# A change to a kernel

A Trainium2 kernel in raw Bass. Each change is traced through the code before it is run; then its result is given, and at the end why.

## The inputs

From the reference program:

~~~python
kernel_name = 'mk_cond_seq_d2_seqx_r8_5b48ae'
~~~

The reference program's inputs, by name, type and shape:

~~~text
x: float32 [32, 128, 128]
cond_1024: float32 [32, 128]
mask_BxSxSx11_ik0: int32 [32, 128, 128, 11]
L0_cond_W_mod: float32 [128, 768]
L0_cond_b_mod: float32 [768]
L0_cond_W_qkv: float32 [128, 3072]
L0_cond_W_out: float32 [1024, 128]
L0_cond_b_out: float32 [128]
L0_cond_W1: float32 [128, 512]
L0_cond_b1: float32 [512]
L0_cond_W2: float32 [512, 128]
L0_cond_b2: float32 [128]
L1_cond_W_self: float32 [128, 256]
L1_cond_b_self: float32 [128]
L1_cond_w_bias: float32 [11]
L1_cond_b_bias: float32 []
L1_cond_Wq: float32 [2, 128, 128]
L1_cond_bq: float32 [2, 128]
L1_cond_Wk: float32 [2, 128, 128]
L1_cond_bk: float32 [2, 128]
L1_cond_Wout: float32 [2, 16, 8, 128]
L1_cond_bout: float32 [2, 128]
~~~

## The kernel

This version passes the check below. Parts that the changes do not touch are left out, as marked.

~~~python
import numpy as np
import concourse.bass as bass
from concourse import mybir
from contextlib import ExitStack
B, T, D = 32, 128, 128
PAIRS = B // 2
HEADS, DH = 16, 64
INNER = HEADS * DH
CHUNKS = INNER // 128
MLP = 512
MCH = MLP // 128
EPS = 1e-5
QSCALE = DH ** -0.5
NG = 20
L = 11
GH, GD = 16, 8
GSCALE = float(GD) ** -0.5
NEG = -9000000000000000.0
ROWS = 3
COLS = 6
F32 = mybir.dt.float32
F32R = mybir.dt.float32r
I32 = mybir.dt.int32
ALU = mybir.AluOpType
ACT = mybir.ActivationFunctionType
AX = mybir.AxisListType
# ... lines 27 to 29 left out
    def __init__(self, sync=None, gpsimd=None, tensor=None, scalar=None, vector=None, **parts):
        self.sync, self.gpsimd, self.tensor, self.scalar, self.vector = sync, gpsimd, tensor, scalar, vector
        self.parts = parts
class Step:
    def __init__(self, half, par):
        self.half, self.par, self.n = half, par, half * 2 + par
def zero_wait(eng, s, value):
    if not isinstance(value, int) or value > 0:
        eng.wait_ge(s, value)
KEPT = 11
def setup_phase(nc, g, a, ctx):
    def sb(name, shape, dt=F32):
        return ctx.enter_context(nc.sbuf_tensor(name, shape, dt))
    def sem(name):
        return ctx.enter_context(nc.semaphore(name))
# ... lines 45 to 54 left out
    rows = sb("rows_sb", [B, ROWS, 128])
    col_ps = g.bank[0][:, 0:5 * B].rearrange("p (j b) -> p j b", j=5)
    row_ps = g.bank[1][0:B, 0:256].rearrange("p (j f) -> p j f", j=2)
    SPLIT = 512
    PARTS = 3 * INNER // SPLIT
    ORDER = (0, 2, 1, 3, 4, 5)
# ... lines 61 to 75 left out
    COL_OF = (0, 1, 3, 4, 5)
    ROW_OF = 2
    def sync(sp):
# ... lines 79 to 96 left out
        assert len(kept) == KEPT
        for dst, src in kept:
            sp.dma_start(dst, src).then_inc(g.kept_loaded, 16)
    def gpsimd(pool):
        pool.memset(g.ident[:], 0.0).then_inc(ident_steps, 1)
        pool.wait_ge(ident_steps, 1)
        pool.affine_select(out=g.ident[:], in_=g.ident[:], compare_op=ALU.not_equal, fill=1.0, base=0,
                           pattern=[[-1, 128]], channel_multiplier=1).then_inc(ident_steps, 1)
        small = [(b2T[:], a["b2T"]),
                 (b_gate[:], a["b_mod"][ROW_OF * 128:ROW_OF * 128 + 128].partition_broadcast(B)),
                 (b_out[:], a["b_out"].partition_broadcast(B))]
        for dst, src in small:
            pool.dma_start(dst, src).then_inc(small_loaded, 16)
    def store_rows(pool):
        pool.wait_ge(g.row_steps, ROWS)
        pool.dma_start(g.rows_d, rows[:]).then_inc(rows_stored, 16)
        pool.wait_ge(rows_stored, 16)
    def scalar(act):
        act.wait_ge(cond_loaded, 16)
        act.activation(sigT[:], cT[:], ACT.Exp, scale=-1.0).then_inc(sig_exp, 1)
        for n in ORDER:
            act.wait_ge(wqkv_loaded[n], 16)
            cols = slice(n * SPLIT, (n + 1) * SPLIT)
            act.activation(g.wq_hi[:, cols], w_raw[:, cols], ACT.Copy,
                           scale=QSCALE if n < 2 else 1.0).then_inc(hi_ready, 1)
        act.wait_ge(w1_loaded, 16)
        act.activation(g.w1_hi[:], w1_raw[:], ACT.Copy).then_inc(hi_ready, 1)
    def make_silu(dve):
        dve.wait_ge(sig_exp, 1)
        dve.tensor_scalar(sigT[:], sigT[:], 1.0, None, ALU.add).then_inc(silu_steps, 1)
        dve.wait_ge(silu_steps, 1)
        dve.reciprocal(siluT[:], sigT[:]).then_inc(silu_steps, 1)
        dve.wait_ge(silu_steps, 2)
        dve.tensor_tensor(siluT[:], siluT[:], cT[:], ALU.mult).then_inc(silu_steps, 1)
    def save_columns(dve):
        dve.wait_ge(cols_ready, 1)
        dve.wait_ge(b_modT_loaded, 16)
        for n, j in enumerate(COL_OF):
            last = dve.tensor_scalar(g.modT[:, :, n], col_ps[:, n, :], b_modT[:, j:j + 1],
                                     float(n in (1, 3)), ALU.add, ALU.add)
        last.then_inc(cols_saved, 1)
        dve.wait_ge(cols_saved, 1)
    def save_rows(dve):
        dve.wait_ge(small_loaded, 16 * 3)
        dve.tensor_scalar(g.modT[:, :, 5], g.modT[:, :, 4], b2T[:], None, ALU.mult)
        dve.wait_ge(rows_ready, 1)
        dve.tensor_tensor(rows[:, 0, :], row_ps[:, 0, :], b_gate[:], ALU.add).then_inc(g.row_steps, 1)
        dve.tensor_copy(rows[:, 2, :], row_ps[:, 1, :]).then_inc(g.row_steps, 1)
        dve.wait_ge(g.row_steps, 2)
        dve.tensor_tensor(rows[:, 1, :], rows[:, 0, :], b_out[:], ALU.mult).then_inc(g.row_steps, 1)
    def split(dve, k):
        n = ORDER[k]
        cols = slice(n * SPLIT, (n + 1) * SPLIT)
        dve.wait_ge(hi_ready, k + 1)
        dve.scalar_tensor_tensor(out=g.wq_lo[:, cols], in0=w_raw[:, cols],
                                 scalar=QSCALE if n < 2 else 1.0,
                                 in1=g.wq_hi[:, cols].bitcast(F32),
                                 op0=ALU.mult, op1=ALU.subtract).then_inc(g.split_ready, 1)
    def split_w1(dve):
        dve.wait_ge(hi_ready, PARTS + 1)
        dve.tensor_tensor(g.w1_lo[:], w1_raw[:], g.w1_hi[:].bitcast(F32), ALU.subtract).then_inc(g.split_ready, 1)
    def tensor(pe):
        pe.wait_ge(silu_steps, 3)
        pe.wait_ge(wmod_loaded, 16)
        for n, j in enumerate(COL_OF):
            last = pe.matmul(col_ps[:, n, :], w_mod[:, j, :], siluT[:], start=True, stop=True)
        last.then_inc(cols_ready, 1)
        pe.matmul(row_ps[:, 0, :], siluT[:], w_mod[:, ROW_OF, :], start=True, stop=True)
        pe.wait_ge(wself_loaded, 16)
        pe.matmul(row_ps[:, 1, :], cT[:], g.w_self[:, 1, :], start=True, stop=True).then_inc(rows_ready, 1)
        pe.wait_ge(ident_steps, 2)
# ... lines 168 to 170 left out
def attention_phase(nc, g, ctx, setup, ffn, graph):
    def sb(name, shape, dt=F32):
        return ctx.enter_context(nc.sbuf_tensor(name, shape, dt))
    def sem(name):
        return ctx.enter_context(nc.semaphore(name))
# ... lines 176 to 197 left out
    x1 = sb("x1", [128, 2, D])
    s_ps = [g.bank[n][:].rearrange("p (e j k) -> p e j k", e=2, j=4) for n in range(2)]
    t_ps = [g.bank[2][:, 512 * n:512 * n + 512] for n in range(2)]
    proj_ps = [g.bank[3][:, 512 * n:512 * n + 512] for n in range(2)]
    x_loaded = sem("x_loaded")
    residual_loaded = sem("residual_loaded")
# ... lines 204 to 223 left out
    TASKS = 14
    def in_body(i, k):
        if i < 0:
            return k not in V1 + (OUT,)
        if i == PAIRS:
            return k == OUT
        return k in V1 or (i > 0 if k == OUT else i < PAIRS - 1)
    def task_count(i, k):
        if not isinstance(i, int):
            return (i - 1) * (TASKS // 2) + task_count(1, k)
        done = [(j, t) for j in range(-1, i + 1) for t in range(k % 2, TASKS, 2) if in_body(j, t)]
        return sum(1 for task in done if task <= (i, k))
    def wait_saved(eng, i, k):
        eng.wait_ge(proj_saved[k % 2], task_count(i, k))
    def wait_bank(eng, i, k):
        zero_wait(eng, proj_saved[k % 2], task_count(i, k) - 1)
    def more(i, k):
        return not isinstance(i, int) or 0 <= i + k < PAIRS
    def run_bodies(eng, body):
        body(0)
        with eng.Fori(1, PAIRS - 2) as i:
            body(i)
        body(PAIRS - 2)
        body(PAIRS - 1)
    def sync(sp):
        setup.sync(sp)
    def gpsimd(pool):
        def load_x(i):
            pool.dma_start(x_in[:], g.x_p[i]).then_inc(x_loaded, 16)
        def load_residual(i):
            for dst, src in ((x_gb, g.x_p[i]), (gate, g.rows_p[i][:, 0, :].partition_broadcast(128)),
                             (gate_b, g.rows_p[i][:, 1, :].partition_broadcast(128))):
                pool.dma_start(dst[:], src).then_inc(residual_loaded, 16)
        def add_bias(i):
            pool.wait_ge(residual_loaded, i * 48 + 48)
            pool.tensor_tensor(x_gb[:], x_gb[:], gate_b[:], ALU.add).then_inc(x_gb_ready, 1)
        def rstd_of(i):
            pool.wait_ge(ln_stats_made, i * 4 + 4)
            pool.tensor_tensor(rstd[:], meanvar[:, :, 1], ln_const[:, 0], ALU.add).then_inc(ln_var_eps, 1)
            pool.wait_ge(ln_var_eps, i + 1)
            pool.tensor_tensor(rstd[:], rstd[:], ln_const[:, 1], ALU.pow).then_inc(ln_rstd_made, 1)
# ... lines 265 to 293 left out
    def tensor(pe):
        def turn_x(i):
            pe.wait_ge(xhat_ready, i * 2 + 4)
            wait_bank(pe, i, XT)
            for b in range(2):
                last = pe.transpose(proj_ps[0][:, b * T:b * T + T], xhat[:, b, :], g.ident[:])
            last.then_inc(proj_full[0], 1)
        def project_qk(i, k):
            c = (QK0 + QK1).index(k)
            wait_bank(pe, i, k)
            for which in range(2):
                dst = proj_ps[k % 2][:, which * 256:which * 256 + 256]
                cols = slice(which * INNER + c * 128, which * INNER + c * 128 + 128)
                pe.matmul(dst, g.wq_hi[:, cols], xT_hi[:], start=True, stop=False)
                pe.matmul(dst, g.wq_hi[:, cols], xT_lo[:], start=False, stop=False)
                last = pe.matmul(dst, g.wq_lo[:, cols], xT_hi[:], start=False, stop=True)
            last.then_inc(proj_full[k % 2], 1)
        def project_v(i, k, half, b):
            wait_bank(pe, i, k)
            cols = slice(2 * INNER + half * 512, 2 * INNER + half * 512 + 512)
            toks = slice(b * T, b * T + T)
            dst = proj_ps[k % 2]
            pe.matmul(dst, xT_hi[:, toks], g.wq_hi[:, cols], start=True, stop=False)
            pe.matmul(dst, xT_hi[:, toks], g.wq_lo[:, cols], start=False, stop=False)
            pe.matmul(dst, xT_lo[:, toks], g.wq_hi[:, cols], start=False,
                      stop=True).then_inc(proj_full[k % 2], 1)
        def scores(i, unit, qk_body, qk_tasks):
            par, half, b = unit % 2, unit // 2 % 2, unit % 2
            for k in qk_tasks[2:]:
                wait_saved(pe, qk_body, k)
            zero_wait(pe, exp_done, i * 32 + (unit - 1) * 8)
            for j in range(4):
                for e in range(2):
# ... lines 327 to 331 left out
        def turn_p(i, unit, grp):
            par = unit % 2
            pe.wait_ge(p_ready, i * 8 + (2 * unit + grp + 1))
            pe.wait_ge(turn_saved[grp], i * 8 + (2 * unit + 1) if grp == 0 else i * 4 + (unit + 1))
            for m in range(4):
                last = pe.transpose(t_ps[grp][:, m * T:m * T + T], p[:, par, 4 * grp + m, :], g.ident[:])
            last.then_inc(turn_full[grp], 1)
        def probs_v(i, unit):
# ... lines 340 to 353 left out
        def project_out(i):
            wait_bank(pe, i, OUT)
            pe.wait_ge(turn_saved[0], i * 8 + 1)
            for b in range(2):
                for c in range(CHUNKS):
                    last = pe.matmul(proj_ps[1][:, b * D:b * D + D], oT[:, b, c, :], g.w_out[:, c, :],
                                     start=(c == 0), stop=(c == CHUNKS - 1))
            last.then_inc(proj_full[1], 1)
# ... lines 362 to 424 left out
        def save(i, k, dst):
            act.wait_ge(proj_full[k % 2], task_count(i, k))
            act.activation(dst, proj_ps[k % 2], ACT.Copy).then_inc(proj_saved[k % 2], 1)
        def save_qk(i, k):
            c = (QK0 + QK1).index(k)
            save(i, k, qk[:, c].rearrange("p w b t -> p (w b t)"))
        def save_v(i, k, half, b):
            save(i, k, v[:, b, half * 512:half * 512 + 512])
# ... lines 433 to 480 left out
        def ln_moments(i):
            dve.wait_ge(x_loaded, i * 16 + 16)
            for b in range(2):
                dve.bn_stats(stats[:, b, :], x_in[:, b, :]).then_inc(ln_stats_made, 1)
        def ln_aggregate():
            for b in range(2):
                dve.bn_aggr(meanvar[:, b, :], stats[:, b, :]).then_inc(ln_stats_made, 1)
        def ln_apply(i):
            dve.wait_ge(ln_rstd_made, i + 1)
            for b in range(2):
                dve.tensor_scalar(xhat[:, b, :], x_in[:, b, :], meanvar[:, b, 0:1], rstd[:, b:b + 1],
                                  ALU.subtract, ALU.mult).then_inc(xhat_ready, 1)
# ... lines 493 to 507 left out
        def row_max(i, unit):
            par = unit % 2
            dve.wait_ge(scores_ready, i * 4 + (unit + 1))
            dve.tensor_reduce(out=neg_max[:, par, :].rearrange("p (e j) -> p e j", e=2), in_=s_ps[par],
                              op=ALU.max, axis=AX.X, negate=True).then_inc(max_ready, 1)
# ... lines 513 to 522 left out
        def save_turned(i, unit, grp):
            dve.wait_ge(turn_full[grp], i * 8 + (2 * unit + 1) if grp == 0 else i * 4 + (unit + 1))
            dve.tensor_copy(pT[:, 4 * grp:4 * grp + 4, :].rearrange("p m t -> p (m t)"),
                            t_ps[grp]).then_inc(turn_saved[grp], 1)
        def save_oT(i, unit):
            half, b = unit // 2, unit % 2
            dve.wait_ge(turn_full[0], i * 8 + (2 * unit + 2))
            dve.tensor_copy(oT[:, b, 4 * half:4 * half + 4, :].rearrange("p c t -> p (c t)"),
                            t_ps[0]).then_inc(turn_saved[0], 1)
        def residual(i):
            flat = lambda t: t[:].rearrange("p b f -> p (b f)")
            dve.wait_ge(x_gb_ready, i)
            dve.wait_ge(proj_full[1], task_count(i, OUT))
            dve.tensor_tensor(flat(gated), proj_ps[1][:, 0:2 * D], flat(gate),
                              ALU.mult).then_inc(proj_saved[1], 1)
            wait_saved(dve, i, OUT)
            dve.tensor_tensor(flat(x1), flat(gated), flat(x_gb), ALU.add).then_inc(x1_ready, 1)
# ... lines 540 to 611 left out
def step_from(s, k):
    return Step(s.half + (s.par + k) // 2, (s.par + k) % 2)
def more(s, k):
    return not isinstance(s.n, int) or 0 <= s.n + k < PAIRS
def ffn_phase(nc, g, ctx, graph):
    def sb(name, shape, dt=F32):
        return ctx.enter_context(nc.sbuf_tensor(name, shape, dt))
    def sem(name):
        return ctx.enter_context(nc.semaphore(name))
    def sems(name):
        return [sem(f"{name}{n}") for n in range(2)]
# ... lines 623 to 637 left out
    gatedT = sb("f_gatedT", [128, 2, T])
    hid_ps = [g.bank[n][:].rearrange("p (c t) -> p c t", c=MCH) for n in range(2)]
    turn_ps = g.bank[2][:, 0:2 * T]
    back_ps = g.bank[2][:, 512:512 + 2 * D]
    out_ps = [g.bank[3][:, 512 * n:512 * n + 2 * T] for n in range(2)]
    x_loaded, res_loaded = sems("f_x_loaded"), sems("f_res_loaded")
    x2_stored = g.x2_stored
# ... lines 645 to 661 left out
    def run_bodies(eng, body, start_graph):
        for n in range(-1, 4):
            body(Step(n // 2, n % 2))
        with eng.Fori(2, PAIRS // 2 - 2) as r:
            body(Step(r, 0))
            body(Step(r, 1))
        for n in range(PAIRS - 4, PAIRS + 2):
            if n == PAIRS and start_graph:
                start_graph(eng)
            body(Step(n // 2, n % 2))
    def sync(sp):
        def load_x(s):
            sp.dma_start(x_in[:, s.par], g.x1_p[s.n]).then_inc(x_loaded[s.par], 16)
        def body(s):
            if more(s, 4):
                sp.wait_ge(xhat_ready, step_from(s, 2).n * 2 + 2)
                load_x(step_from(s, 4))
# ... lines 679 to 685 left out
        def load_res(s):
            pool.dma_start(x_res[:, s.par], g.x1_p[s.n]).then_inc(res_loaded[s.par], 16)
        def rstd_of(s):
            pool.wait_ge(meanvar_made, s.n * 2 + 2)
            pool.tensor_tensor(rstd[:], meanvar[:, :, 1], ln_const[:, 0], ALU.add).then_inc(var_eps, 1)
            pool.wait_ge(var_eps, s.n + 1)
            pool.tensor_tensor(rstd[:], rstd[:], ln_const[:, 1], ALU.pow).then_inc(rstd_made, 1)
        def store(s):
            pool.wait_ge(x2_ready, s.n + 1)
            pool.dma_start(g.x2_p[s.n], x2[:, s.par]).then_inc(x2_stored[s.par], 16)
        def body(s):
            if more(s, 2):
                rstd_of(step_from(s, 2))
            if more(s, -2):
                store(step_from(s, -2))
                if more(s, 0):
                    load_res(s)
# ... lines 703 to 713 left out
    def tensor(pe):
        def turn(s):
            pe.wait_ge(xhat_ready, s.n * 2 + 2)
            zero_wait(pe, modulated, s.n)
            for b in range(2):
                last = pe.transpose(turn_ps[:, b * T:b * T + T], xhat[:, b, :], g.ident[:])
            last.then_inc(turned, 1)
        def hidden(s, first):
            if first == 0:
                pe.wait_ge(xT_split, s.n * 2 + 2)
            for c in range(first, first + 2):
                dst, cols = hid_ps[s.par][:, c, :], slice(c * 128, c * 128 + 128)
                pe.matmul(dst, g.w1_hi[:, cols], xT_hi[:], start=True, stop=False)
                pe.matmul(dst, g.w1_hi[:, cols], xT_lo[:], start=False, stop=False)
                last = pe.matmul(dst, g.w1_lo[:, cols], xT_hi[:], start=False, stop=True)
            last.then_inc(hid_full, 1)
        def output(s):
            pe.wait_ge(gelu_done, s.n * 4 + 4)
            zero_wait(pe, gated, s.n - 1)
            for c in range(MCH):
                last = pe.matmul(out_ps[s.par], g.w2[:, c, :], hT[:, s.par, c, :],
                                 start=(c == 0), stop=(c == MCH - 1))
            last.then_inc(out_full, 1)
        def turn_back(s):
            pe.wait_ge(gated, s.n + 1)
            zero_wait(pe, x2_ready, s.n)
            for b in range(2):
                last = pe.transpose(back_ps[:, b * D:b * D + D], gatedT[:, b, :], g.ident[:])
            last.then_inc(turned_back, 1)
        def body(s):
# ... lines 744 to 753 left out
        def start_graph(pe):
            pe.wait_ge(gated, PAIRS - 1)
            graph.parts["turn_first"](pe)
        run_bodies(pe, body, start_graph)
    def scalar(act):
        def gelu(s, first):
            act.wait_ge(hid_full, s.n * 2 + (first // 2 + 1))
            for c in range(first, first + 2):
                act.activation(hT[:, s.par, c, :], hid_ps[s.par][:, c, :], ACT.Gelu,
                               bias=g.b1T[:, c:c + 1]).then_inc(gelu_done, 1)
        def modulate(s):
            act.wait_ge(mod_cols_ready, s.n + 1)
            act.wait_ge(turned, s.n + 1)
            zero_wait(act, xT_split, s.n * 2)
            for b in range(2):
                last = act.activation(xT[:, b, :], turn_ps[:, b * T:b * T + T], ACT.Identity,
                                      scale=mod_cols[:, s.par, b, 3:4], bias=mod_cols[:, s.par, b, 2:3])
            last.then_inc(modulated, 1)
        def gate(s):
            act.wait_ge(gate_cols_ready, s.n + 1)
            act.wait_ge(out_full, s.n + 1)
            zero_wait(act, turned_back, s.n)
            for b in range(2):
                last = act.activation(gatedT[:, b, :], out_ps[s.par][:, b * T:b * T + T], ACT.Identity,
                                      scale=gate_cols[:, s.par, b, 4:5], bias=gate_cols[:, s.par, b, 5:6])
            last.then_inc(gated, 1)
        def body(s):
            if more(s, 0):
                gelu(s, 0)
            if more(s, 1):
                modulate(step_from(s, 1))
            if more(s, 0):
                gelu(s, 2)
            if more(s, -1):
                gate(step_from(s, -1))
        run_bodies(act, body, graph.parts["save_first"])
    def vector(dve, first=False):
        def moments(s):
            dve.wait_ge(x_loaded[s.par], s.half * 16 + 16)
            for b in range(2):
                dve.bn_stats(stats[:, b, :], x_in[:, s.par, b, :]).then_inc(stats_made, 1)
            dve.wait_ge(stats_made, s.n * 2 + 2)
            dve.memset(stats_seen[:], 0.0)
            for b in range(2):
                dve.bn_aggr(meanvar[:, b, :], stats[:, b, :]).then_inc(meanvar_made, 1)
        def normalise(s):
            dve.wait_ge(rstd_made, s.n + 1)
            for b in range(2):
                dve.tensor_scalar(xhat[:, b, :], x_in[:, s.par, b, :], meanvar[:, b, 0:1], rstd[:, b:b + 1],
                                  ALU.subtract, ALU.mult).then_inc(xhat_ready, 1)
        def copy_cols(dst, s, ready):
            at = bass.ds(s.n * 2, 2) if not isinstance(s.n, int) else slice(2 * s.n, 2 * s.n + 2)
            dve.tensor_copy(dst[:, s.par], g.modT[:, at, :]).then_inc(ready, 1)
        def split(s):
            flat = xT[:].rearrange("p b t -> p (b t)")
            dve.wait_ge(modulated, s.n + 1)
            zero_wait(dve, hid_full, s.n * 2)
            dve.tensor_copy(xT_hi[:], flat).then_inc(xT_split, 1)
            dve.wait_ge(xT_split, s.n * 2 + 1)
            dve.tensor_tensor(xT_lo[:], flat, xT_hi[:].bitcast(F32), ALU.subtract).then_inc(xT_split, 1)
        def residual(s):
            flat = lambda t: t[:, s.par].rearrange("p b f -> p (b f)")
            dve.wait_ge(res_loaded[s.par], s.half * 16 + 16)
            zero_wait(dve, x2_stored[s.par], s.half * 16)
            dve.wait_ge(turned_back, s.n + 1)
            dve.tensor_tensor(flat(x2), back_ps, flat(x_res), ALU.add).then_inc(x2_ready, 1)
        def body(s):
            if more(s, 2):
                moments(step_from(s, 2))
            if more(s, 1):
                copy_cols(mod_cols, step_from(s, 1), mod_cols_ready)
            if more(s, -1):
                copy_cols(gate_cols, step_from(s, -1), gate_cols_ready)
            if more(s, -2):
                residual(step_from(s, -2))
            if more(s, 1):
                split(step_from(s, 1))
            if more(s, 2):
                normalise(step_from(s, 2))
        if first:
            body(Step(-1, 0))
            return
        run_bodies(dve, body, graph.parts["self_first"])
    return Programs(sync=sync, gpsimd=gpsimd, tensor=tensor, scalar=scalar, vector=vector,
                    rstd_first=lambda pool: gpsimd(pool, True), normalise_first=lambda dve: vector(dve, True))
def graph_phase(nc, g, ctx):
    def sb(name, shape, dt=F32):
        return ctx.enter_context(nc.sbuf_tensor(name, shape, dt))
    def sem(name):
        return ctx.enter_context(nc.semaphore(name))
    def sems(name):
        return [sem(f"{name}{n}") for n in range(2)]
    HC = 128 // NG
    KC = HC * NG
    GCH = -(-GH // HC)
    HM = GH * NG
    GW = GD + 1
    BM = 2 * NG
    x_in = sb("g_x_in", [128, 2, 2, D])
    x_res = sb("g_x_res", [128, 2, 2, D])
    q_row = sb("g_q_row", [128, 2, 2, D])
    a0_raw = sb("g_a0_raw", [128, 2, 2, NG * L], I32)
    ODD = 64
    EROWS = ODD + BM
    LP = (L + 1) // 2
    a1_raw = g.early[0:EROWS, 0:2 * T * L].bitcast(I32).rearrange("p (n c) -> p n c", n=2)
    a1_f = sb("g_a1_f", [EROWS, T * L])
    label_sum = sb("g_label_sum", [EROWS, LP, 2, BM])
    a0_f = sb("g_a0_f", [128, BM, L])
    a0_w = sb("g_a0_w", [128, BM, L])
    cond = sb("g_cond", [128, BM])
    label = sb("g_label", [128, BM])
    off = sb("g_off", [128, 2, BM])
    bias = sb("g_bias", [128, 2, 2, 2, NG])
    row_sum = sb("g_row_sum", [128, 2])
    nonzero = sb("g_nonzero", [128, 2])
    self_add = sb("g_self_add", [128, 2, D])
    self_nat = sb("g_self", [128, 2, D])
    self_b = sb("g_self_b", [128, 2, 2, D])
    b_gsum = sb("g_b_sum", [128, D])
    xT = sb("g_xT", [128, 2 * T])
    selfT = sb("g_selfT", [128, 2, T])
    q_bias = sb("g_q_bias", [128, 2])
    qT = sb("g_qT", [128, 2, 2, T])
    kT = sb("g_kT", [128, 2, 2, NG])
    kvT6 = sb("g_kvT6", [128, 2, HC, NG])
    k_block = sb("g_k_block", [128, 2, 2, 2, GH, NG])
    v_mask = sb("g_v_mask", [KC, GH, GD])
    v_block = sb("g_v_block", [KC, 2, 2, 2, GH, GW])
    w = sb("g_w", [128, 2, 2, GH, NG])
    w_max = sb("g_w_max", [128, 2, 2 * GH])
    wT = sb("g_wT", [KC, 2, GCH, T])
    r_sum = sb("g_r_sum", [128, 2, 2, GH])
    o = sb("g_o", [128, 2, 2, 2, GH * GD])
    o_sum = sb("g_o_sum", [128, 2, D])
    y = sb("g_y", [128, 2, 2, D])
    aff_ps = [g.bank[n][:].rearrange("p (d c) -> p d c", d=2)[:, :, 0:HM]
              .rearrange("p d (h m) -> p d h m", h=GH) for n in range(2)]
    out_ps = [g.bank[n][:, 0:2 * GH * GW].rearrange("p (d h v) -> p d h v", d=2, h=GH) for n in range(2)]
    wT_ps = [g.bank[2][:, 512 * n:512 * n + GCH * T] for n in range(2)]
    misc_ps = [g.bank[3][:, 512 * (1 - n):512 * (1 - n) + 512] for n in range(2)]
    x_loaded, res_loaded, q_row_loaded = sems("g_x_loaded"), sems("g_res_loaded"), sems("g_q_row_loaded")
    a0_loaded, a1_loaded = sems("g_a0_loaded"), sems("g_a1_loaded")
    y_stored = sems("g_y_stored")
    a0_cast = sem("g_a0_cast")
    a1_cast = sem("g_a1_cast")
    weighted = sem("g_weighted")
    adj_summed = sem("g_adj_summed")
    off_ready = sem("g_off_ready")
    bias_ready = sem("g_bias_ready")
    summed = sem("g_summed")
    nonzero_ready = sem("g_nonzero_ready")
    self_add_ready = sem("g_self_add_ready")
    self_b_ready = sem("g_self_b_ready")
    kv6_ready = sem("g_kv6_ready")
    misc_full = sems("g_misc_full")
    misc_saved = sems("g_misc_saved")
    k_block_ready = sem("g_k_block_ready")
    aff_full = sem("g_aff_full")
    biased = sem("g_biased")
    max_ready = sem("g_max_ready")
    shifted = sem("g_shifted")
    exp_done = sem("g_exp_done")
    wT_full = sems("g_wT_full")
    wT_saved = sems("g_wT_saved")
    out_full = sem("g_out_full")
    r_sum_ready = sem("g_r_sum_ready")
    o_ready = sem("g_o_ready")
    o_added = sem("g_o_added")
    y_ready = sem("g_y_ready")
    consts_set = sem("g_consts_set")
    label_sum_cleared = sem("g_label_sum_cleared")
    mask_steps = sem("g_mask_steps")
    K, ADJ, Q, XT, V, SELF, SELFT = (0, 1, 2, 3, (4, 6), 5, 7)
    TASKS = 8
    AHEAD = {K: 1, ADJ: 1, Q: 1, XT: 2, V[0]: 1, V[1]: 1, SELF: 2, SELFT: 2}
    def task_count(s, k):
        return (s.n - AHEAD[k] + 1) * (TASKS // 2) + k // 2 + (1 if k % 2 == 0 else 4)
    def wait_saved(eng, s, k):
        eng.wait_ge(misc_saved[k % 2], task_count(s, k))
    def wait_full(eng, s, k):
        eng.wait_ge(misc_full[k % 2], task_count(s, k))
        return misc_ps[k % 2], misc_saved[k % 2]
    def wait_free(eng, s, k):
        zero_wait(eng, misc_saved[k % 2], task_count(s, k) - 1)
        return misc_ps[k % 2], misc_full[k % 2]
    def run_bodies(eng, body):
        for n in range(-1, 4):
            body(Step(n // 2, n % 2))
        with eng.Fori(2, PAIRS // 2 - 2) as r:
            body(Step(r, 0))
            body(Step(r, 1))
        for n in range(PAIRS - 4, PAIRS + 1):
            body(Step(n // 2, n % 2))
    def unit_count(s, b):
        return s.n * 2 + (b + 1)
    adj_p = g.adj.rearrange("(i b) t m l -> i b t m l", b=2)
    zero = Step(0, 0)
    def mask_values(pool):
        pool.memset(v_mask[:], 1.0).then_inc(mask_steps, 1)
        pool.wait_ge(mask_steps, 1)
        steps = 1
        for c in range(GCH):
            heads = min(HC, GH - c * HC)
            part = v_mask[:, c * HC:c * HC + heads, :]
            for base, mult, step_h in ((0, 1, -NG), (NG - 1, -1, NG)):
                pool.affine_select(out=part, in_=part, compare_op=ALU.is_ge, fill=0.0, base=base,
                                   pattern=[[step_h, heads], [0, GD]], channel_multiplier=mult
                                   ).then_inc(mask_steps, 1)
                steps += 1
                pool.wait_ge(mask_steps, steps)
    def set_constants(dve):
        dve.wait_ge(g.kept_loaded, KEPT * 16)
        dve.memset(label_sum[:], 0.0).then_inc(label_sum_cleared, 1)
        dve.wait_ge(label_sum_cleared, 1)
        for j in range(L):
            at = slice(j % 2 * ODD, j % 2 * ODD + BM)
            dve.tensor_scalar(label_sum[at, j // 2, 0], g.ident[at, at], g.w_bias[at, j:j + 1], None, ALU.mult)
            dve.tensor_copy(label_sum[at, j // 2, 1], g.ident[at, at])
        dve.wait_ge(mask_steps, 1 + 2 * GCH)
        for n in range(2):
            for b in range(2):
                dve.tensor_copy(v_block[:, n, b, :, :, GD],
                                v_mask[:, :, 0].unsqueeze(1).broadcast_to([KC, 2, GH]))
        dve.tensor_scalar(q_bias[:], g.gqk_b[:, 0:2], GSCALE, None, ALU.mult)
        dve.tensor_tensor(b_gsum[:], g.b_gout[:, 0:D], g.b_gout[:, D:2 * D], ALU.add).then_inc(consts_set, 1)
    def sync(sp):
        def load(s):
            sp.dma_start(x_in[:, s.par], g.x2_p[s.n]).then_inc(x_loaded[s.par], 16)
            sp.dma_start(q_row[:, s.par],
                         g.rows_p[s.n][:, 2, :].partition_broadcast(128)).then_inc(q_row_loaded[s.par], 16)
            for b in range(2):
                rows = adj_p[s.n][b, 0:NG].rearrange("m t l -> m (t l)")
                sp.dma_start(a1_raw[b * NG:b * NG + NG, s.par], rows).then_inc(a1_loaded[s.par], 16)
                sp.dma_start(a1_raw[ODD + b * NG:ODD + b * NG + NG, s.par, 0:T * L - 1],
                             rows[:, 1:T * L]).then_inc(a1_loaded[s.par], 16)
            sp.dma_start(a0_raw[:, s.par],
                         adj_p[s.n][:, :, 0:NG, :].rearrange("b t m l -> t b (m l)")
                         ).then_inc(a0_loaded[s.par], 16)
        def body(s):
            if more(s, 4):
                done = step_from(s, 2)
                sp.wait_ge(a0_cast, done.n + 1)
                sp.wait_ge(a1_cast, done.n + 1)
                sp.wait_ge(self_add_ready, done.n * 2 + 2)
                load(step_from(s, 4))
        for n in range(2):
            sp.wait_ge(g.x2_stored[n], 16)
            load(Step(0, n))
        for n in range(2):
            sp.wait_ge(g.x2_stored[n], PAIRS // 2 * 16)
        body(Step(-1, 0))
        run_bodies(sp, body)
    def gpsimd(pool, first=False):
        def block_keys(s, b):
            if b == 0:
                wait_saved(pool, s, K)
            pool.tensor_tensor(k_block[:, s.par, b], g.blockmask[:].rearrange("p (h m) -> p h m", h=GH).unsqueeze(1)
                               .broadcast_to([128, 2, GH, NG]),
                               kT[:, :, b, :].unsqueeze(2).broadcast_to([128, 2, GH, NG]),
                               ALU.mult).then_inc(k_block_ready, 1)
        def sum_outputs(s):
            pool.wait_ge(o_ready, unit_count(s, 1))
            pool.tensor_tensor(o_sum[:], o[:, s.par, :, 0, :], o[:, s.par, :, 1, :],
                               ALU.add).then_inc(o_added, 1)
            pool.wait_ge(o_added, s.n * 2 + 1)
            pool.tensor_tensor(o_sum[:], o_sum[:], self_b[:, s.par], ALU.add).then_inc(o_added, 1)
        def add_output_bias(s):
            zero_wait(pool, o_added, s.n * 2 - 2)
            wait_saved(pool, s, SELF)
            pool.tensor_tensor(self_b[:, s.par], self_nat[:],
                               b_gsum[:].unsqueeze(1).broadcast_to([128, 2, D]), ALU.add).then_inc(self_b_ready, 1)
        def weigh_labels(s):
            pool.wait_ge(a0_cast, s.n + 1)
            pool.tensor_tensor(a0_w[:], a0_f[:], g.w_bias[:].unsqueeze(1).broadcast_to([128, BM, L]),
                               ALU.mult).then_inc(weighted, 1)
        def store(s):
            pool.wait_ge(y_ready, s.n + 1)
            pool.dma_start(g.out_p[s.n], y[:, s.par]).then_inc(y_stored[s.par], 16)
        def load_res(s):
            pool.dma_start(x_res[:, s.par], g.x2_p[s.n]).then_inc(res_loaded[s.par], 16)
        def body(s):
            if more(s, 1):
                block_keys(step_from(s, 1), 0)
                block_keys(step_from(s, 1), 1)
            if more(s, -1):
                sum_outputs(step_from(s, -1))
            if more(s, 1):
                add_output_bias(step_from(s, 1))
            if more(s, 2):
                weigh_labels(step_from(s, 2))
            if more(s, -1):
                store(step_from(s, -1))
                if more(s, 1):
                    load_res(step_from(s, 1))
        if first:
            weigh_labels(zero)
            return
        load_res(zero)
        load_res(Step(0, 1))
        pool.wait_ge(consts_set, 1)
        run_bodies(pool, body)
        for n in range(2):
            pool.wait_ge(y_stored[n], PAIRS // 2 * 16)
    def tensor(pe, first=False):
        def turn_x(s):
            pe.wait_ge(x_loaded[s.par], s.half * 16 + 16)
            bank, full = wait_free(pe, s, XT)
            for b in range(2):
                last = pe.transpose(bank[:, b * T:b * T + T], x_in[:, s.par, b, :], g.ident[:])
            last.then_inc(full, 1)
        def self_features(s):
            bank, full = wait_free(pe, s, SELF)
            for b in range(2):
                last = pe.matmul(bank[:, b * D:b * D + D], xT[:, b * T:b * T + T], g.w_self[:, 0, :],
                                 start=True, stop=True)
            last.then_inc(full, 1)
        def turn_self(s):
            bank, full = wait_free(pe, s, SELFT)
            for b in range(2):
                last = pe.transpose(bank[:, b * T:b * T + T], self_nat[:, b, :], g.ident[:])
            last.then_inc(full, 1)
        def keys(s):
            wait_saved(pe, s, SELFT)
            bank, full = wait_free(pe, s, K)
            for d in range(2):
                last = pe.matmul(bank[:, d * BM:d * BM + BM], g.gqk_w[:, 2 + d, :],
                                 selfT[:, :, 0:NG], start=True, stop=True)
            last.then_inc(full, 1)
        def sum_edges(s):
            pe.wait_ge(a1_cast, s.n + 1)
            bank, full = wait_free(pe, s, ADJ)
            by_label = a1_f[:].rearrange("p (t l) -> p t l", l=L)
            for j in range(LP):
                last = pe.matmul(bank[:, 0:2 * BM], by_label[:, :, 2 * j],
                                 label_sum[:, j].rearrange("p w r -> p (w r)"), start=(j == 0), stop=(j == LP - 1))
            last.then_inc(full, 1)
        def queries(s):
            bank, full = wait_free(pe, s, Q)
            for d in range(2):
                last = pe.matmul(bank[:, d * 2 * T:d * 2 * T + 2 * T], g.gqk_w[:, d, :],
                                 selfT[:].rearrange("p b t -> p (b t)"), start=True, stop=True)
            last.then_inc(full, 1)
        def values(s, b):
            pe.wait_ge(kv6_ready, s.n + 1)
            bank, full = wait_free(pe, s, V[b])
            pe.matmul(bank[0:KC, 0:2 * GH * GD], kvT6[:, b].rearrange("p h m -> p (h m)"),
                      g.gout_w[:].rearrange("p d v -> p (d v)"), start=True, stop=True).then_inc(full, 1)
        def affinity(s, b):
            if b == 0:
                wait_saved(pe, s, Q)
            pe.wait_ge(k_block_ready, unit_count(s, b))
            zero_wait(pe, o_ready, unit_count(s, b) - 2)
            for d in range(2):
                last = pe.matmul(aff_ps[b][:, d].rearrange("p h m -> p (h m)"), qT[:, d, b, :],
                                 k_block[:, s.par, b, d].rearrange("p h m -> p (h m)"), start=True, stop=True)
            last.then_inc(aff_full, 1)
        def turn_w(s, b):
            pe.wait_ge(exp_done, unit_count(s, b))
            for d in range(2):
                zero_wait(pe, wT_saved[d], unit_count(s, b) - 1)
                flat = w[:, b, d].rearrange("p h m -> p (h m)")
                for c in range(GCH):
                    rows = min(KC, HM - c * KC)
                    last = pe.transpose(wT_ps[d][0:rows, c * T:c * T + T], flat[:, c * KC:c * KC + rows],
                                        g.ident[:])
                last.then_inc(wT_full[d], 1)
        def weights_v(s, b):
            wait_saved(pe, s, V[b])
            for d in range(2):
                pe.wait_ge(wT_saved[d], unit_count(s, b))
                for c in range(GCH):
                    rows = min(KC, HM - c * KC)
                    heads = slice(c * HC, c * HC + rows // NG)
                    last = pe.matmul(out_ps[b][:, d, heads, :].rearrange("p h v -> p (h v)"),
                                     wT[0:rows, d, c, :],
                                     v_block[0:rows, s.par, b, d, heads, :].rearrange("p h v -> p (h v)"),
                                     start=True, stop=True)
            last.then_inc(out_full, 1)
        def body(s):
            here, nxt, second = more(s, 0), more(s, 1), more(s, 2)
            if nxt:
                keys(step_from(s, 1))
                sum_edges(step_from(s, 1))
            if here:
                turn_w(s, 0)
                affinity(s, 1)
            if nxt:
                queries(step_from(s, 1))
            if second:
                turn_x(step_from(s, 2))
            if here:
                weights_v(s, 0)
            if nxt:
                values(step_from(s, 1), 0)
            if second:
                self_features(step_from(s, 2))
            if here:
                turn_w(s, 1)
            if nxt:
                affinity(step_from(s, 1), 0)
                values(step_from(s, 1), 1)
            if second:
                turn_self(step_from(s, 2))
            if here:
                weights_v(s, 1)
        if first:
            turn_x(zero)
            self_features(zero)
            turn_self(zero)
            return
        pe.wait_ge(consts_set, 1)
        run_bodies(pe, body)
    def scalar(act, first=False):
        def cast_queries(s):
            zero_wait(act, adj_summed, s.n * 2)
            act.wait_ge(a0_loaded[s.par], s.half * 16 + 16)
            act.activation(a0_f[:].rearrange("p r l -> p (r l)"), a0_raw[:, s.par].rearrange("p b c -> p (b c)"),
                           ACT.Copy).then_inc(a0_cast, 1)
        def cast_keys(s):
            act.wait_ge(a1_loaded[s.par], s.half * 64 + 64)
            act.activation(a1_f[:], a1_raw[:, s.par], ACT.Copy).then_inc(a1_cast, 1)
        def save_xT(s):
            src, saved = wait_full(act, s, XT)
            act.activation(xT[:], src[:, 0:2 * T], ACT.Copy).then_inc(saved, 1)
        def save_selfT(s):
            src, saved = wait_full(act, s, SELFT)
            act.activation(selfT[:].rearrange("p b t -> p (b t)"), src[:, 0:2 * T], ACT.Copy).then_inc(saved, 1)
        def copy_keys(s):
            wait_saved(act, s, SELFT)
            act.activation(kvT6[:], selfT[:, :, 0:NG].unsqueeze(2).broadcast_to([128, 2, HC, NG]),
                           ACT.Copy).then_inc(kv6_ready, 1)
        def save_q(s):
            src, saved = wait_full(act, s, Q)
            for d in range(2):
                last = act.activation(qT[:, d].rearrange("p b t -> p (b t)"), src[:, d * 2 * T:d * 2 * T + 2 * T],
                                      ACT.Identity, bias=q_bias[:, d:d + 1], scale=GSCALE)
            last.then_inc(saved, 1)
        def save_k(s):
            src, saved = wait_full(act, s, K)
            for d in range(2):
                last = act.activation(kT[:, d].rearrange("p b m -> p (b m)"), src[:, d * BM:d * BM + BM],
                                      ACT.Identity, bias=g.gqk_b[:, 2 + d:3 + d])
            last.then_inc(saved, 1)
        def weights(s, b):
            act.wait_ge(shifted, unit_count(s, b))
            flat = w[:, b].rearrange("p d h m -> p (d h m)")
            act.activation(flat, flat, ACT.Exp).then_inc(exp_done, 1)
        def save_wT(s, b):
            for d in range(2):
                act.wait_ge(wT_full[d], unit_count(s, b))
                full_rows = HM // KC
                act.activation(wT[:, d, 0:full_rows, :].rearrange("p c t -> p (c t)"),
                               wT_ps[d][0:KC, 0:full_rows * T], ACT.Copy)
                rest = HM - full_rows * KC
                act.activation(wT[0:rest, d, full_rows, :], wT_ps[d][0:rest, full_rows * T:GCH * T],
                               ACT.Copy).then_inc(wT_saved[d], 1)
        def body(s):
            here, nxt, second = more(s, 0), more(s, 1), more(s, 2)
            if nxt:
                save_k(step_from(s, 1))
            if here:
                save_wT(s, 0)
            if nxt:
                copy_keys(step_from(s, 1))
            if second:
                cast_queries(step_from(s, 2))
            if nxt:
                save_q(step_from(s, 1))
            if second:
                save_xT(step_from(s, 2))
            if here:
                weights(s, 1)
            if second:
                cast_keys(step_from(s, 2))
            if here:
                save_wT(s, 1)
            if second:
                save_selfT(step_from(s, 2))
            if nxt:
                weights(step_from(s, 1), 0)
        if first:
            save_xT(zero)
            cast_keys(zero)
            cast_queries(zero)
            save_selfT(zero)
            return
        act.wait_ge(consts_set, 1)
        run_bodies(act, body)
    def vector(dve, first=False):
        def sum_rows(s):
            dve.wait_ge(x_loaded[s.par], s.half * 16 + 16)
            dve.reduce_sum(row_sum[:], x_in[:, s.par], AX.X).then_inc(summed, 1)
        def find_nonzero(s):
            dve.wait_ge(summed, s.n + 1)
            dve.tensor_scalar(nonzero[:], row_sum[:], 0.0, None, ALU.not_equal).then_inc(nonzero_ready, 1)
        def add_self_terms(s):
            dve.wait_ge(nonzero_ready, s.n + 1)
            dve.wait_ge(q_row_loaded[s.par], s.half * 16 + 16)
            for b in range(2):
                dve.scalar_tensor_tensor(out=self_add[:, b, :], in0=q_row[:, s.par, b, :],
                                         scalar=nonzero[:, b:b + 1], in1=g.b_self[:], op0=ALU.mult,
                                         op1=ALU.add).then_inc(self_add_ready, 1)
        def save_self(s):
            dve.wait_ge(self_add_ready, s.n * 2 + 2)
            zero_wait(dve, self_b_ready, s.n)
            src, saved = wait_full(dve, s, SELF)
            dve.tensor_tensor(self_nat[:], src[:, 0:2 * D].rearrange("p (b f) -> p b f", b=2), self_add[:],
                              ALU.add).then_inc(saved, 1)
        def edge_sums(s):
            dve.wait_ge(weighted, s.n + 1)
            dve.reduce_sum(cond[:], a0_f[:], AX.X).then_inc(adj_summed, 1)
            dve.reduce_sum(label[:], a0_w[:], AX.X).then_inc(adj_summed, 1)
        def edge_bias(s):
            dve.wait_ge(adj_summed, s.n * 2 + 1)
            dve.tensor_scalar(off[:, 0], cond[:], 0.0, NEG, ALU.is_le, ALU.mult).then_inc(off_ready, 1)
            src, saved = wait_full(dve, s, ADJ)
            dve.tensor_scalar(off[:, 1], src[:, BM:2 * BM], 0.0, NEG, ALU.is_le, ALU.mult).then_inc(off_ready, 1)
            dve.wait_ge(adj_summed, s.n * 2 + 2)
            dve.wait_ge(off_ready, s.n * 2 + 2)
            for d, sums in ((0, label[:]), (1, src[:, 0:BM])):
                dve.scalar_tensor_tensor(out=bias[:, s.par, d].rearrange("p b m -> p (b m)"), in0=sums,
                                         scalar=g.b_bias[:], in1=off[:, d], op0=ALU.add,
                                         op1=ALU.add).then_inc(saved if d else bias_ready, 1)
        def save_v(s, b):
            src, saved = wait_full(dve, s, V[b])
            dve.tensor_tensor(v_block[:, s.par, b, :, :, 0:GD],
                              src[0:KC, 0:2 * GH * GD].rearrange("p (d h v) -> p d h v", d=2, h=GH),
                              v_mask[:].unsqueeze(1).broadcast_to([KC, 2, GH, GD]), ALU.mult).then_inc(saved, 1)
        def add_bias(s, b):
            dve.wait_ge(aff_full, unit_count(s, b))
            if b == 0:
                wait_saved(dve, s, ADJ)
            dve.tensor_tensor(w[:, b], aff_ps[b],
                              bias[:, s.par, :, b, :].unsqueeze(2).broadcast_to([128, 2, GH, NG]),
                              ALU.add).then_inc(biased, 1)
        def shift_scores(s, b):
            rows = w[:, b].rearrange("p d h m -> p (d h) m")
            dve.wait_ge(biased, unit_count(s, b))
            dve.reduce_max(w_max[:, b], rows, AX.X).then_inc(max_ready, 1)
            dve.wait_ge(max_ready, unit_count(s, b))
            dve.tensor_tensor(rows, rows, w_max[:, b].unsqueeze(2).broadcast_to([128, 2 * GH, NG]),
                              ALU.subtract).then_inc(shifted, 1)
        def invert_sums(s, b):
            dve.wait_ge(out_full, unit_count(s, b))
            dve.reciprocal(r_sum[:, b], out_ps[b][:, :, :, GD]).then_inc(r_sum_ready, 1)
        def save_out(s, b):
            dve.wait_ge(r_sum_ready, unit_count(s, b))
            dve.tensor_tensor(o[:, s.par, b].rearrange("p d (h v) -> p d h v", h=GH), out_ps[b][:, :, :, 0:GD],
                              r_sum[:, b].unsqueeze(3).broadcast_to([128, 2, GH, GD]),
                              ALU.mult).then_inc(o_ready, 1)
        def finish(s):
            dve.wait_ge(o_added, s.n * 2 + 2)
            dve.wait_ge(res_loaded[s.par], s.half * 16 + 16)
            zero_wait(dve, y_stored[s.par], s.half * 16)
            flat = lambda t: t.rearrange("p b f -> p (b f)")
            dve.scalar_tensor_tensor(out=flat(y[:, s.par]), in0=flat(o_sum[:]), scalar=0.0,
                                     in1=flat(x_res[:, s.par]), op0=ALU.max, op1=ALU.add).then_inc(y_ready, 1)
        def body(s):
            here, nxt, second = more(s, 0), more(s, 1), more(s, 2)
            if more(s, -1):
                invert_sums(step_from(s, -1), 1)
                save_out(step_from(s, -1), 1)
            if nxt:
                edge_sums(step_from(s, 1))
                edge_bias(step_from(s, 1))
            if here:
                add_bias(s, 1)
                shift_scores(s, 1)
            if second:
                sum_rows(step_from(s, 2))
            if here:
                invert_sums(s, 0)
            if nxt:
                save_v(step_from(s, 1), 0)
            if second:
                find_nonzero(step_from(s, 2))
            if here:
                save_out(s, 0)
            if second:
                add_self_terms(step_from(s, 2))
                save_self(step_from(s, 2))
            if nxt:
                add_bias(step_from(s, 1), 0)
                save_v(step_from(s, 1), 1)
                shift_scores(step_from(s, 1), 0)
            if more(s, -1):
                finish(step_from(s, -1))
        if first:
            sum_rows(zero)
            find_nonzero(zero)
            add_self_terms(zero)
            save_self(zero)
            return
        run_bodies(dve, body)
    return Programs(sync=sync, gpsimd=gpsimd, tensor=tensor, scalar=scalar, vector=vector, mask_values=mask_values,
                    set_constants=set_constants,
                    weigh_first=lambda pool: gpsimd(pool, True), turn_first=lambda pe: tensor(pe, True),
                    save_first=lambda act: scalar(act, True), self_first=lambda dve: vector(dve, True))
def build(nc, a, phases):
    with ExitStack() as ctx:
        def sb(name, shape, dt=F32):
            return ctx.enter_context(nc.sbuf_tensor(name, shape, dt))
        g = Kept()
        g.rows_d = nc.dram_tensor("rows_scratch", (B, ROWS, D), F32, kind="Internal").ap()
        x1_d = nc.dram_tensor("x1_scratch", (B, T, D), F32, kind="Internal").ap()
        x2_d = nc.dram_tensor("x2_scratch", (B, T, D), F32, kind="Internal").ap()
        def of_pairs(t):
            return t.rearrange("(i b) t f -> i t b f", b=2)
        g.x_p, g.x1_p, g.x2_p, g.out_p = of_pairs(a["x"]), of_pairs(x1_d), of_pairs(x2_d), of_pairs(a["out"])
        g.rows_p = g.rows_d.rearrange("(i b) r f -> i b r f", b=2)
        g.adj = a["mask"]
        g.ident = sb("ident", [128, 128])
        g.modT = sb("modT", [128, B, COLS])
        g.wq_hi = sb("w_qkv_hi", [128, 3 * INNER], F32R)
        g.wq_lo = sb("w_qkv_lo", [128, 3 * INNER], F32R)
        g.w_out = sb("w_out_sb", [128, CHUNKS, D])
        g.w1_hi = sb("w1_hi", [128, MLP], F32R)
        g.w1_lo = sb("w1_lo", [128, MLP], F32R)
        g.b1T = sb("b1T_sb", [128, MCH])
        g.w2 = sb("w2_sb", [128, MCH, D])
        g.w_self = sb("w_self_sb", [128, 2, D])
# ... lines 1376 to 1383 left out
        g.kept_loaded = ctx.enter_context(nc.semaphore("kept_loaded"))
        g.row_steps = ctx.enter_context(nc.semaphore("row_steps"))
        g.split_ready = ctx.enter_context(nc.semaphore("split_ready"))
        g.x1_stored = ctx.enter_context(nc.semaphore("x1_stored"))
        g.x2_stored = [ctx.enter_context(nc.semaphore(f"x2_stored{n}")) for n in range(2)]
        g.early = sb("early", [128, 3 * INNER])
        g.wide = sb("wide", [128, CHUNKS * 2 * 2 * T])
        g.bank = [ctx.enter_context(nc.psum_tensor(f"banks{n}", [128, 1024], F32)) for n in range(4)]
# ... lines 1392 to 1401 left out
            def _(sp):
                attention.sync(sp)
                ffn.sync(sp)
                graph.sync(sp)
            @block.gpsimd
            def _(pool):
                attention.gpsimd(pool)
                ffn.gpsimd(pool)
                graph.gpsimd(pool)
            @block.tensor
            def _(pe):
                attention.tensor(pe)
                ffn.tensor(pe)
                graph.tensor(pe)
            @block.scalar
            def _(act):
                attention.scalar(act)
                ffn.scalar(act)
                graph.scalar(act)
            @block.vector
            def _(dve):
                attention.vector(dve)
                ffn.vector(dve)
                graph.vector(dve)
def kernel(**inputs):
# ... lines 1427 to 1449 left out
    for name, value in laid.items():
        value = _np.ascontiguousarray(value)
        arrays[f"in_{name}"] = value
        ap = nc.dram_tensor(f"in_{name}", value.shape, _mybir.dt.from_np(value.dtype), kind="ExternalInput").ap()
        a[name] = ap
    a["out"] = nc.dram_tensor("out_0", (B, T, D), F32, kind="ExternalOutput").ap()
# ... lines 1456 to 1459 left out
~~~

## The check

Each version is built for the chip and then run in the instruction-level simulator with its race detector on. The run must end, and the outputs must be finite and agree with the reference within bounds. A version can fail by a data race, a semaphore race, a deadlock, NaN or inf, wrong values, a read of memory that it has not written, or a refusal by the build. The simulator fills memory that was never written with NaN and refuses most reads of bytes that still belong to an earlier tile. The race detector takes semaphore waits and drains, with what follows from them, as order. Queue order serves between TensorE's matmuls and transposes, except in the row-tile case below; on another engine it does not order a compute instruction's write after an earlier compute instruction's read, whatever the distance. It also counts as data races, when nothing orders them, two engines on one PSUM bank and 32-partition quadrant, reads included; two matmuls from different row tiles of one tiling mode into one bank and quadrant; and two Pool instructions in which different Q7 cores both read or both write the same 16 partitions, the cores being counted from each operand's start partition. A wait on an engine's compute instruction covers its earlier compute instructions. Most reads of SBUF or PSUM bytes last written under another tensor's name are refused, padding included.

## Change 1, to the kernel above

~~~diff
--- before.py
+++ after.py
@@ -868,7 +868,7 @@
     row_sum = sb("g_row_sum", [128, 2])
     nonzero = sb("g_nonzero", [128, 2])
     self_add = sb("g_self_add", [128, 2, D])
-    self_nat = sb("g_self", [128, 2, D])
+    self_nat = sb("g_self", [128, 2, 2, D])
     self_b = sb("g_self_b", [128, 2, 2, D])
     b_gsum = sb("g_b_sum", [128, D])
     xT = sb("g_xT", [128, 2 * T])
@@ -1021,7 +1021,7 @@
         def add_output_bias(s):
             zero_wait(pool, o_added, s.n * 2 - 2)
             wait_saved(pool, s, SELF)
-            pool.tensor_tensor(self_b[:, s.par], self_nat[:],
+            pool.tensor_tensor(self_b[:, s.par], self_nat[:, s.par],
                                b_gsum[:].unsqueeze(1).broadcast_to([128, 2, D]), ALU.add).then_inc(self_b_ready, 1)
         def weigh_labels(s):
             pool.wait_ge(a0_cast, s.n + 1)
@@ -1071,7 +1071,7 @@
         def turn_self(s):
             bank, full = wait_free(pe, s, SELFT)
             for b in range(2):
-                last = pe.transpose(bank[:, b * T:b * T + T], self_nat[:, b, :], g.ident[:])
+                last = pe.transpose(bank[:, b * T:b * T + T], self_nat[:, s.par, b, :], g.ident[:])
             last.then_inc(full, 1)
         def keys(s):
             wait_saved(pe, s, SELFT)
@@ -1256,9 +1256,9 @@
                                          op1=ALU.add).then_inc(self_add_ready, 1)
         def save_self(s):
             dve.wait_ge(self_add_ready, s.n * 2 + 2)
-            zero_wait(dve, self_b_ready, s.n)
+            zero_wait(dve, self_b_ready, s.n - 1)
             src, saved = wait_full(dve, s, SELF)
-            dve.tensor_tensor(self_nat[:], src[:, 0:2 * D].rearrange("p (b f) -> p b f", b=2), self_add[:],
+            dve.tensor_tensor(self_nat[:, s.par], src[:, 0:2 * D].rearrange("p (b f) -> p b f", b=2), self_add[:],
                               ALU.add).then_inc(saved, 1)
         def edge_sums(s):
             dve.wait_ge(weighted, s.n + 1)
~~~

### Trace

1. Hunks in order.
 - `self_nat` grows from [128, 2, D] to [128, 2, 2, D], 1024 to 2048 bytes per partition.
 - `add_output_bias` (Pool) reads `self_nat[:, s.par]`.
 - `turn_self` (PE) reads `self_nat[:, s.par, b, :]`.
 - `save_self` (DVE) waits `self_b_ready` for `s.n - 1` instead of `s.n`, and writes `self_nat[:, s.par]`.

2. Space and shapes. The growth is 1 KiB per partition; the total cannot be formed with allocations left out. `self_nat[:, s.par]` is [128, 2, 128], matching `self_add[:]`, the rearranged PSUM source and `self_b[:, s.par]`. The transpose input is [128, 128] fp32 in SBUF. All operands start at partition 0.

3. Is each half of `self_nat` written before it is read? Pool waits `wait_saved(pool, s, SELF)`, which is `misc_saved[1]` at (n-1)*4+2+4 = 4n+2. PE's `wait_free(pe, s, SELFT)` waits (4n+3)-1 = 4n+2. Both name the increment of `save_self(s)`, and the parity matches.

4. Can `save_self(s)` overwrite a half still being read? The old tenant is s-2. At n=2 the wait is `self_b_ready` >= 1, so `add_output_bias(0)` is done; at n=8, >= 7 covers step 6; at n=15, >= 14 covers step 13. For n=0 and 1 no wait is needed. PE's `turn_self(s-2)` has count 4n-5, below the `misc_full[1]` value 4n+2 that `wait_full` demands. The buffer itself is safe.

5. What else did the old wait carry? `self_b_ready` >= n covered Pool's earlier instructions. In Pool's body(s-1) the order is `block_keys(s, 0)`, `block_keys(s, 1)`, `sum_outputs(s-2)`, `add_output_bias(s)`. So the old `save_self(s+1)`, waiting for s+1, came after both `block_keys(s)` reads of `kT`. The new one waits for s, ending at `add_output_bias(s-1)` in the body before.

6. Who overwrites `kT`? It is single: `kT = sb("g_kT", [128, 2, 2, NG])`. ACT's `save_k(s+1)` writes all of it at the start of body(s), after only `wait_full(act, s, K)`. Take s=0: `save_k(1)` waits `misc_full[0]` >= 4*1+1 = 5, from PE `keys(1)`. That waits `misc_saved[1]` >= 7 (SELFT of step 1) and `misc_saved[0]` >= 4 (V[1] of step 0).

7. Does the SELFT path still reach Pool? `save_selfT(1)` follows `turn_self(1)`, which follows `save_self(1)`. Before, that waited `self_b_ready` >= 1, ordering `block_keys(0, 1)`. Now the value is 0, and `zero_wait` emits nothing. In the loop, at s+1 = 6, the wait is 5, which ends at `add_output_bias(4)` and not at `block_keys(5, 1)`.

8. Does any other path close it?
 - V[1] path: `save_v(s, 1)` waits for `values(s, 1)`. PE before that has `affinity(s, 0)`, with `k_block_ready` >= 2s+1, which covers only `block_keys(s, 0)`.
 - `affinity(s, 1)`, with 2s+2, stands in PE's body(s) after `keys(s+1)`.
 - ACT's `weights(s, 0)` waits `shifted`, which stems from `affinity(s, 0)`.
 - ACT's `cast_queries(s+1)` waits `adj_summed` >= 2s+2, so `edge_sums(s)`, whose `weighted` >= s+1 comes from Pool's body(s-2), or the early call for step 0.
 - `finish(s-2)` waits `o_added`, but stands after `save_v(s, 1)` and `save_self(s+1)` on DVE, so neither carries it.

 None reaches `block_keys(s, 1)`.

9. Do the bytes overlap? `block_keys(s, 1)` reads `kT[:, :, 1, :]`; `save_k` writes `kT[:, d]` over both b for d = 0, 1. They share 2*20 floats on each partition, with Pool reading and ACT writing. The Trainium skill's architecture page says engines run in parallel and synchronise only through semaphores.

10. Other passengers of the old wait. `o[:, s.par]` is rewritten after `finish(s-2)` has waited `o_added`, so it holds. `self_add` is rewritten after DVE has waited on `out_full`, whose PE producer follows `turn_self` and thus SELF's save; in the opening bodies, `aff_full` gives the same PE coverage. `k_block` is rewritten after `wait_saved(pool, s, K)`, which follows `keys(s)` and so `affinity(s-2, 1)`. No cycle appears, since a wait was only loosened.

11. Forecast: the double buffer is sound, but loosening `zero_wait(dve, self_b_ready, s.n - 1)` removes the only order between Pool's `kT` read in `block_keys(s, 1)` and ACT's write in `save_k(s+1)`. It is first met at s=0. A data race is expected; wrong values would need the timing to realise it.

Verdict before the run: it fails with a data race (chance of passing: 5 in 100).

### Result

The version failed with a data race.

~~~text
RaceCondition: Single-core race (core 0)
WRITE(g_kT) without proper synchronization with prior op READ(g_kT) which is Pool instruction #219, but this WRITE is only synchronized with Pool instructions through #218.
Prior Instruction I-572 :  PL TensorTensor out=[dt.float32@g_k_block_set+640:[[2560, 128], [1, 640]]] in=[dt.float32@blockmask_set:[[320, 128], [0, 2], [1, 320]], dt.float32@g_kT_set+20:[[80, 128], [40, 2], [0, 16], [1, 20]]] op=AluOpType.mult  update:S[g_k_block_ready]++1
Current Instruction I-3516 : ACT Activation wait:S[g_misc_full0]>=5 out=[dt.float32@g_kT_set:[[80, 128], [1, 40]]] in=[dt.float32@banks3_set+512:[[1024, 128], [1, 40]], dt.float32@gqk_b_set+2:[[4, 128], [1, 1]], 1, 0] func=ActivationFunctionType.Identity 
~~~

## Trying a fix

Steps 5 to 9 found this fault: Pool #219, I-572, is `block_keys(0, 1)` reading `g_kT_set+20`; I-3516 is `save_k(1)` with `g_misc_full0>=5`, ordered only through #218. `save_k(s)` itself must wait for both reads of step s-1, `k_block_ready` >= 2s, leaving `save_self` loosened.

~~~diff
--- before.py
+++ after.py
@@ -1191,4 +1191,5 @@
             last.then_inc(saved, 1)
         def save_k(s):
+            zero_wait(act, k_block_ready, s.n * 2)
             src, saved = wait_full(act, s, K)
             for d in range(2):
~~~

At step 1 the count is 2, which names I-572 itself; in general 2s ends at `block_keys(s-1, 1)`. That Pool call needs only `save_k(s-1)` and work from earlier bodies, and the old `save_self` wait already implied it, so a deadlock is unlikely. The increments left uncounted follow `save_k(s)`. The remaining risk is another passenger of the old wait; those in step 10 keep their own orders. The build already accepted the larger buffer. Chance of passing: 92 in 100.

The patched version passed the check.

The run passed, so the patched `save_k` is ordered after both key reads. The wait cures the fault without extra order beyond what the single `kT` demands; the old `save_self` wait implied it too. The two halves of `self_nat` and the loosened wait stay, and nothing of the change is given up. The patched version was not run on a chip.

## Why change 1 failed

Bytes that one engine reads may be rewritten by another only once each earlier read of them is covered by a wait or a drain, directly or through a chain. Before the change, `self_b_ready` counted Pool's `add_output_bias(s)`, which stands after both `block_keys(s, b)`, so the wait in `save_self(s+1)` protected `kT` too. By the architecture page only semaphores order the engines, so a chip may overwrite keys still being read.

The trace in hindsight. The forecast was right, and steps 5 to 9 decided it: no path other than the old wait reached `block_keys(s, 1)`. The message agrees with step 8 that the b = 0 read stays ordered.

One detail is false. Step 10 says that in the opening bodies `aff_full` gives the PE coverage for `self_add`. In DVE's body(-1) the first `aff_full` wait, in `add_bias(0, 0)`, stands after `add_self_terms(1)`. One cover there is the `misc_full` wait in `edge_bias(0)`: its producer `sum_edges(0)` follows `turn_self(0)`, which waited for the save of `save_self(0)`. The wait for `nonzero_ready` at 2 in `add_self_terms(1)` is another, since `find_nonzero(1)` follows `save_self(0)` on DVE and a wait on an engine's compute instruction covers its earlier compute instructions. From body(0) on, `out_full` serves, so the conclusion that `self_add` is safe holds, and the patched version passed with these lines unchanged.

To carry over. When a change doubles a buffer and loosens its reuse wait, list the earlier instructions on the signalling engine that the old wait also covered, with what those had waited for, and check that each later conflicting access to the bytes they read or write is still ordered after them, directly or through a chain of waits.
